# A change to a kernel

A Trainium2 kernel in raw Bass. Each change is traced through the code before it is run; then its result is given, and at the end why.

## The inputs

From the reference program:

~~~python
kernel_name = 'mk_xattn_ffn_d4_seqx_r4_a17d77'
~~~

The reference program's inputs, by name, type and shape:

~~~text
x: float32 [8, 256, 256]
ctx_1024: float32 [8, 77, 256]
fside_SxS2_0: float32 [256, 77]
L0_xattn_Wq: float32 [16, 256, 16]
L0_xattn_bq: float32 [16, 16]
L0_xattn_Wk: float32 [16, 256, 16]
L0_xattn_bk: float32 [16, 16]
L0_xattn_Wv: float32 [16, 256, 16]
L0_xattn_bv: float32 [16, 16]
L0_xattn_Wo: float32 [256, 256]
L0_xattn_bo: float32 [256]
L0_ffn_w1: float32 [1024, 256]
L0_ffn_conv_w: float32 [1024, 1, 3]
L0_ffn_conv_b: float32 [1024]
L0_ffn_w2: float32 [256, 1024]
L1_xattn_Wq: float32 [256, 256]
L1_xattn_Wk: float32 [256, 256]
L1_xattn_Wv: float32 [256, 256]
L1_xattn_Wp: float32 [256, 256]
L1_xattn_bp: float32 [256]
L1_xattn_ln_g: float32 [16]
L1_xattn_ln_b: float32 [16]
L1_ffn_in_proj_w: float32 [768, 256]
L1_ffn_in_proj_b: float32 [768]
L1_ffn_out_w: float32 [256, 256]
L1_ffn_out_b: float32 [256]
L1_ffn_gate_w: float32 [8, 256]
L1_ffn_gate_b: float32 [8]
L1_ffn_w1: float32 [8, 1024, 256]
L1_ffn_b1: float32 [8, 1024]
L1_ffn_w2: float32 [8, 256, 1024]
L1_ffn_b2: float32 [8, 256]
L1_ffn_ln1_g: float32 [256]
L1_ffn_ln1_b: float32 [256]
L1_ffn_ln2_g: float32 [256]
L1_ffn_ln2_b: float32 [256]
L2_xattn_Wq: float32 [256, 256]
L2_xattn_Wkv: float32 [256, 512]
L2_xattn_Wo: float32 [256, 256]
L2_xattn_rel_bias: float32 [32, 16]
L2_ffn_signatures_raw: float32 [64, 256]
L2_ffn_knot_values: float32 [8]
L2_ffn_temperature: float32 [1]
L2_ffn_compress_w1: float32 [256, 64]
L2_ffn_compress_b1: float32 [64]
L2_ffn_compress_w2: float32 [64, 2]
L2_ffn_compress_b2: float32 [2]
L2_ffn_spline_w1: float32 [64, 2, 16]
L2_ffn_spline_b1: float32 [64, 16]
L2_ffn_spline_w2: float32 [64, 16, 1]
L2_ffn_spline_b2: float32 [64, 1]
L2_ffn_directions: float32 [64, 256]
L2_ffn_norm_gamma: float32 [256]
L2_ffn_norm_beta: float32 [256]
L2_ffn_output_scale: float32 [1]
L3_ffn_weight: float32 [256, 256]
~~~

## The kernel

This version passes the check below. Parts that the changes do not touch are left out, as marked.

~~~python
import itertools
from contextlib import ExitStack
import numpy as np
import concourse.bass as bass
from concourse import mybir
F32 = mybir.dt.float32
BF16 = mybir.dt.bfloat16
U32 = mybir.dt.uint32
ALU = mybir.AluOpType
ACT = mybir.ActivationFunctionType
AX = mybir.AxisListType
P = 128
B = 8
S = 256
T = S // P
NT = B * T
D = 256
C = D // P
S2 = 77
H = 16
DH = D // H
HC = H // C
HB = 4
FF = 1024
FC = FF // P
E = 8
# ... lines 27 to 63 left out
    at = names.index(first)
    end = names.index(LOADS0[LOADS0.index(first) + 1]) if first != LOADS0[-1] else len(names)
    return slice(sum(PACK0[n] for n in names[:at]), sum(PACK0[n] for n in names[:end]))
class Chain:
    def __init__(self, eng, sem):
        self.eng, self.sem, self.base, self.reg, self.per, self.n = eng, sem, 0, None, 0, 0
    def begin(self, reg, per):
        self.reg, self.per, self.n = reg, per, 0
# ... lines 72 to 81 left out
    def sync(self):
# ... lines 83 to 85 left out
        self.eng.wait_ge(self.sem, value)
# ... lines 87 to 89 left out
def program(nc, pack0, pack1, pack2, x_in, ctx_in, ctxT_in, w1T_in, w2T_in, ew1_in, ew2_in, out):
    with ExitStack() as ctx:
        def sb(name, shape, dt=F32):
            return ctx.enter_context(nc.sbuf_tensor(name, shape, dt))
        def sem(name):
            return ctx.enter_context(nc.semaphore(name))
# ... lines 96 to 107 left out
        PS = ctx.enter_context(nc.psum_tensor("PS", [P, 8, 512], F32))
        assert N2 + KEEP0 <= N0, (N2 + KEEP0, N0)
        w = {}
        for tensor, pack, at in ((W0, PACK0, 0), (W1, PACK1, 0), (W0, PACK2, KEEP0)):
# ... lines 112 to 114 left out
        ident, ones, blk, iota = w["ident"], w["ones"], w["blk"], w["iota"]
        def kc(name, n):
            return w[name].rearrange("p (c n) -> p c n", c=C)
        def bank(b, n=512, at=0, parts=P):
            return PS[0:parts, b, at:at + n]
# ... lines 120 to 137 left out
        in_first, in_x, in_ctx, in_w0, in_w2, in_ffn = (sem(n) for n in ("in_first", "in_x", "in_ctx", "in_w0", "in_w2", "in_ffn"))
        stage_done = sem("stage_done")
        stage_number = {n: k + 1 for k, n in enumerate(STAGES)}
        dve_chain, pool_chain = sem("dve_chain"), sem("pool_chain")
# ... lines 142 to 155 left out
        def stage_end(eng, name):
            eng.drain().then_inc(stage_done, 1)
            eng.wait_ge(stage_done, 4 * stage_number[name])
        def stage_left(eng):
            eng.drain().then_inc(stage_done, 1)
        def stage_passed(eng, name):
            eng.wait_ge(stage_done, 4 * stage_number[name])
        var_ready, rstd_ready, z_ready = (sem(n) for n in ("var_ready", "rstd_ready", "z_ready"))
        def nth(s, i):
            return i + B * NORMS.index(s["stage"])
# ... lines 166 to 176 left out
        NCH = 10
        CHUNKS = [min(P * c, HS - P) for c in range(NCH)]
        FIRST = [at // S2 for at in CHUNKS]
# ... lines 180 to 182 left out
        for c in range(NCH):
            at, done = CHUNKS[c], (CHUNKS[c - 1] + P if c else 0)
            while done < at + P:
                h = done // S2
# ... lines 187 to 193 stand in the diff
            return t[:, at:at + KB_WORDS].rearrange("p (m w b s) -> p m w b s", m=C, w=2, b=B)
        def vb_view(t, at):
            return t[:, at:at + VB_WORDS].rearrange("p (c k b d) -> p c k b d", c=NCH, k=MAXS, b=B)
# ... lines 197 to 209 left out
        a_VB = {0: vb_view(scr, KB_WORDS), 1: vb_view(scr, 12288 - VB_WORDS), 2: vb_view(big, 0)}
# ... lines 211 to 216 left out
        def tile_buffers(cut):
            return ([cut(NCH * P).rearrange("p (c n) -> p c n", c=NCH) for _ in range(2)], cut(D),
# ... lines 219 to 221 left out
        a_PT, a_O, a_OT, a_QT = ({0: first, 1: first, 2: last} for first, last in zip(early, late))
        cut.at = C * FF + FC * D + (C * FF + FC * D) // 2 + FC * (S + 2)
# ... lines 224 to 303 left out
        def att_sp(sp, lay):
# ... lines 305 to 307 left out
            for c, k, r0, r1, h, s0, s1 in (PIECES[0::2] if lay == 0 else PIECES):
                sp.dma_start(a_VB[lay][r0:r1, c, k, :, :], a_V[lay][s0:s1, h, :, :]).then_inc(s["vb_done"], 16)
# ... lines 310 to 330 left out
        def query_vars(v, ch, j):
# ... lines 332 to 334 left out
            v.tensor_scalar(a_qvar[j % 2], a_qvar[j % 2], 1.0 / DH, EPS, ALU.mult, ALU.add).then_inc(s["qvar_ready"], 1)
# ... lines 336 to 345 left out
        def att_dve(v, ch, lay):
# ... lines 347 to 376 left out
            def normed(u):
                o3 = bank(6 + u % 2, H * (DH + 1)).rearrange("p (h d) -> p h d", h=H)
                v.wait_ge(s["o_full"], PTILE(lay, u) + 1)
                if u:
                    v.wait_ge(s["on_ready"], PTILE(lay, u))
                ch.link(v.reciprocal(a_rec, o3[:, :, DH]))
                v.tensor_tensor(a_O[lay].rearrange("p (h d) -> p h d", h=H), o3[:, :, 0:DH],
                                a_rec.unsqueeze(2).broadcast_to([P, H, DH]), ALU.mult).then_inc(s["on_ready"], 1)
            def residual(u):
                if lay != 2:
                    v.wait_ge(s["xb_ready"], SAMPLE(lay, u // T) + 1)
                v.wait_ge(s["y_full"], PTILE(lay, u) + 1)
# ... lines 389 to 402 left out
            def centered(name, wsum):
# ... lines 404 to 407 left out
                v.tensor_tensor(w3, w3, wsum.unsqueeze(2).broadcast_to([P, C * H, DH]), ALU.subtract).then_inc(s["w_centered"], 1)
            def gains():
# ... lines 410 to 412 left out
                v.tensor_scalar(a_gq[:, 1:2], w["b1"], 8.0 / DH, None, ALU.mult).then_inc(s["w_centered"], 1)
# ... lines 414 to 684 left out
        def extra_kept(a, lay, kind, j):
# ... lines 686 to 714 left out
            else:
                a.activation(a_QT[lay][j % 2], bank(b).rearrange("p (c n) -> p c n", c=C), ACT.Copy).then_inc(s["ring_free"], 1)
        def att_act(a, lay):
# ... lines 718 to 723 left out
            def exps(u):
                a.wait_ge(s["sub_ready"], PTILE(lay, u) + 1)
                a.activation(a_sc[lay][u % 3], a_sc[lay][u % 3], ACT.Exp, scale=scale).then_inc(s["p_ready"], 1)
            def probs(u, g):
                taken("p", u, g)
                n = 4 if g < 2 else 2
                a.activation(a_PT[lay][u % 2][:, 4 * g:4 * g + n, :], bank(ring_bank(lay, "p", u, g), n * P).rearrange("p (c n) -> p c n", c=n),
                             ACT.Copy).then_inc(s["ring_free"], 1)
# ... lines 732 to 745 left out
            def outs(u):
                a.wait_ge(s["ot_full"], PTILE(lay, u) + 1)
                a.activation(a_OT[lay], bank(6 + u % 2, D).rearrange("p (c n) -> p c n", c=C), ACT.Copy).then_inc(s["ot_ready"], 1)
# ... lines 749 to 754 left out
            if lay == 0:
                a.wait_ge(s["v_psum"], 6)
                a.activation(w["bo0"], bank(7, D), ACT.Copy)
                a.activation(w["bp1"], bank(7, D, D), ACT.Copy).then_inc(s["w_centered"], 1)
# ... lines 759 to 890 left out
        def att_pe(pe, lay):
# ... lines 892 to 897 left out
            def out_biases_spread():
# ... lines 899 to 903 left out
                pe.matmul(bank(7, D, D), ones[0:1, :], w["bp1"][0:1, :], start=True, stop=True).then_inc(s["v_psum"], 1)
# ... lines 905 to 908 left out
            def scores(u):
# ... lines 910 to 919 left out
                for m in range(C):
                    for r in range(4):
                        rows = slice(r * QROWS, (r + 1) * QROWS)
# ... lines 923 to 933 left out
            def outputs(u, g):
                if g == 0:
                    if u == 0:
                        pe.wait_ge(s["ring_free"], ring[(lay, "p", 0, 0)] + 1)
                        if lay != 1:
                            clocked(pe, take("p", 0, 2), 4)
# ... lines 940 to 946 left out
                    if u >= 2:
                        pe.wait_ge(s["y_done"], PTILE(lay, u) - 1)
# ... lines 949 to 956 stand in the diff
                for c in range(C):
                    ins = pe.transpose(bank(6 + u % 2, P, c * P), a_O[lay][:, c * P:(c + 1) * P], ident)
                ins.then_inc(s["ot_full"], 1)
            def projected(u):
                pe.wait_ge(s["ot_ready"], PTILE(lay, u) + 1)
                for c in range(C):
                    ins = pe.matmul(bank(6 + u % 2, D, D), a_OT[lay][:, c, :], wo[:, c, :], start=(c == 0),
                                    stop=(c == C - 1))
                ins.then_inc(s["y_full"], 1)
            if lay == 0:
# ... lines 967 to 978 left out
                clocked(pe, 6, 3)
# ... lines 980 to 983 left out
                clocked(pe, 6, 4)
                extra("q", 1)
                clocked(pe, 6, 4)
# ... lines 987 to 1006 left out
            for u in range(NT + 1):
# ... lines 1008 to 1014 left out
                if lay == 1 and u == NT:
                    pe.wait_ge(in_w2, 16)
# ... lines 1017 to 1048 left out
                if lay == 1 and u == NT:
                    pe.matmul(bank(2, D, D), ones, w["out_b"], start=True, stop=True)
                    pe.matmul(bank(3, E), ones, w["gate_b"], start=True, stop=True).then_inc(qkv["bias_psum"], 1)
# ... lines 1052 to 1136 left out
        def hidden_biases(a):
            a.wait_ge(in_ffn, IN_FFN)
            new, old = hidden_halves(f_bias), hidden_halves(w["conv_b"])
            for c in range(2):
                for r in range(2):
                    a.activation(new[c * HALF:(c + 1) * HALF, :, r, :], old[r * HALF:(r + 1) * HALF, :, c, :],
                                 ACT.Copy).then_inc(ffn0["w_ready"], 1)
# ... lines 1144 to 1401 left out
        def ffn0_act(a):
# ... lines 1403 to 1409 left out
            def normed(i):
                rows_turned(a, i)
# ... lines 1412 to 1475 left out
        def ffn0_pe(pe):
            s = ffn0
            def normed(i):
                quantized_turned(pe, i)
# ... lines 1480 to 1581 left out
        s_xT = two(lambda: cut(D).rearrange("p (c n) -> p c n", c=C))
# ... lines 1583 to 1587 left out
        x_dif = cut(4 * 2).rearrange("p (n k) -> p n k", n=4)
# ... lines 1589 to 1592 left out
        x_sel = cut(NT * E).rearrange("p (n e) -> p n e", n=NT)
        x_run = cut((NT + 1) * E).rearrange("p (n e) -> p n e", n=NT + 1)
# ... lines 1595 to 1612 left out
        e_slot = [scr[:, 0:4096], scr[:, 4096:8192], big[:, 2 * NT * D:2 * NT * D + 4096]]
# ... lines 1614 to 1628 left out
        samp = sems("samp", "row8_ready", "eb2_psum", "eb2_kept", "v_loaded", "prod_ready", "b_dve", "b_pe", "sub_ready", "exp_ready",
# ... lines 1630 to 1632 left out
        moe = sems("moe", "xT_psum", "xT_ready", "h_psum", "h_act", "h_dve", "y_psum", "y_dve", "y_sent")
        in_rows, rows_stored, last_stored = sem("in_rows"), sem("rows_stored"), sem("last_stored")
        rows_gathered = [sem(f"rows_gathered{n}") for n in range(6)]
        in_expert = [sem(f"in_expert{n}") for n in range(3)]
        norm2 = sems("norm2")
        def clocked(pe, b, n, at=0):
            size = 512 - at
            for _ in range(n):
                pe.matmul(bank(b, size, at), identb[:, :], identb[:, :].unsqueeze(1).broadcast_to([P, size // P, P]), start=True, stop=True)
# ... lines 1642 to 1663 left out
        def qkv_dve(v, ch):
# ... lines 1665 to 1676 left out
            def body(j, r, last):
# ... lines 1678 to 1687 left out
            v.tensor_copy(x_row8, ident[:, 0:E].unsqueeze(2).broadcast_to([P, E, P])).then_inc(samp["row8_ready"], 1)
# ... lines 1689 to 1692 left out
        def qkv_pool(g):
# ... lines 1694 to 1696 left out
            def body(j, r, last):
# ... lines 1698 to 1702 left out
        def qkv_act(a):
            s = qkv
            a.sem_inc(s["zT_ready"], 2)
            def transposed(j, r):
                a.wait_ge(s["zT_psum"], j + 3)
                a.activation(q_zT[r], bank(5 * r).rearrange("p (c n) -> p c n", c=C), ACT.Copy).then_inc(s["zT_ready"], 1)
            def body(j, r, last):
# ... lines 1710 to 1715 left out
            a.activation(w["out_b"], bank(2, D, D), ACT.Copy).then_inc(s["bias_ready"], 1)
            transposed(0, 0)
            qkv_samples(a, body)
        def qkv_pe(pe):
# ... lines 1720 to 1729 left out
            def body(j, r, last):
# ... lines 1731 to 1743 left out
            clocked(pe, 6, 3)
            qkv_samples(pe, body)
        UNITS = T * B
        BATCHES = [(0, 4), (4, 8), (8, 11), (11, 14), (14, 16)]
# ... lines 1748 to 1751 left out
        ON_PE = [u for u in range(UNITS) if u % 4 and u > 2]
        def turns(us, u):
# ... lines 1754 to 1759 stand in the diff
        SCATTERED = {8: (0,), 9: (1,), 10: (2,), 11: (3,), 12: (4,), 13: (5, 6, 7), 14: (8,), 15: (9, 10), 17: (11, 12, 13), 19: (14, 15)}
        TAKES = [it for it in range(1, LAST + 1) if it <= UNITS or batch_at(it, 3) is not None or batch_at(it, 4) is not None]
        def half_of(m, a):
            return m.rearrange("p (b a) d -> p a b d", a=T)[:, a, :, :]
        V_PSUM = PS[:, 0:4, :].rearrange("p b (r h d) -> p (b r) h d", r=2, h=H)
        LG_AT, RANK_AT, TOTAL_AT = D, D + UNITS * E, D + UNITS * E + 4 * E
# ... lines 1766 to 1772 stand in the diff
        bias_taken = sem("bias_taken")
        rel4 = zeros[:, 0:4 * H]
        def bias_tables_sp(sp):
            first = {name: sum(list(PACK1.values())[:n]) for n, name in enumerate(PACK1)}
# ... lines 1777 to 1784 left out
        def bias_products(pe, n, b):
            t, k0, kn = BIAS_PARTS[n]
            for k in range(k0, k0 + kn, 4):
                at = t * P + (S2 - 1) - k
                kg = min(4, k0 + kn - k)
                ins = pe.matmul(bank(b, kg * H, (k - k0) * H), w["onehot"][0:kg * BUCKETS, at:at + P], rel4[0:kg * BUCKETS, 0:kg * H],
                                start=True, stop=True)
            ins.then_inc(at_["w_centered"], 1)
        def bias_kept(a, n, b):
            t, k0, kn = BIAS_PARTS[n]
            a.wait_ge(at_["w_centered"], 5 + n + 1)
            a.activation(BIAS2[:, t, :, k0:k0 + kn], bank(b, kn * H).rearrange("p (k h) -> p h k", h=H),
                         ACT.Copy).then_inc(bias_taken, 1)
        def samp_dve(v, ch):
            s = samp
            def scores(u):
# ... lines 1801 to 1803 left out
                if u in ON_PE:
                    v.wait_ge(s["b_pe"], turns(ON_PE, u))
                    raw = bank(7, H * B).rearrange("p (t h) -> p h t", h=H)
                else:
                    if u:
                        v.wait_ge(s["prod_ready"], u + turns(ON_PE, u))
                    v.tensor_reduce(sc.rearrange("p h t -> p t h"), s_prod[u % 2].rearrange("p (t h d) -> p t h d", t=B, h=H),
                                    AX.X, ALU.add).then_inc(s["b_dve"], 1)
                    v.wait_ge(s["b_dve"], turns(ON_DVE, u))
# ... lines 1813 to 1821 left out
            def values(u):
                p = s_SC[u % 2].rearrange("p (h t) -> p t h", h=H).unsqueeze(3).broadcast_to([P, B, H, DH])
                v.wait_ge(s["v_loaded"], 4 * (u // B) + 4)
                if u >= 2:
                    v.wait_ge(s["d_psum"], u - 1)
                v.tensor_tensor(s_vprod[u % 2].rearrange("p (t h d) -> p t h d", t=B, h=H), V_PSUM, p,
                                ALU.mult).then_inc(s["vprod_ready"], 1)
            def measured(u):
                y = bank(6, D)
                ch.link(v.bn_stats(s_stats[u % 2], y))
                v.bn_aggr(s_mv[u % 2], s_stats[u % 2]).then_inc(s["var_ready"], 1)
                v.wait_ge(s["var_ready"], u + 1)
                if u >= 2:
                    v.wait_ge(s["x1_ready"], u - 1)
                v.scalar_tensor_tensor(out=s_yg[u % 2], in0=y, scalar=s_mv[u % 2][:, 0:1], in1=w["ln1g"],
                                       op0=ALU.subtract, op1=ALU.mult).then_inc(s["y_taken"], 1)
            def normed(u):
                v.wait_ge(s["rstd_ready"], u + 1)
                v.wait_ge(s["y_taken"], turns(TAKES, u + 1))
                v.scalar_tensor_tensor(out=m_X1[:, tile_of(u), :], in0=s_yg[u % 2], scalar=s_rstd[u % 2], in1=w["ln1b"],
                                       op0=ALU.mult, op1=ALU.add).then_inc(s["x1_ready"], 1)
            def logits_read(q, last_read):
                a, b = BATCHES[q]
                lg = bank(6, (b - a) * E, LG_AT + E * a).rearrange("p (n e) -> p n e", e=E)
                ins = v.tensor_tensor(x_lg[:, 0:b - a, :], lg, w["gate_b"].unsqueeze(1).broadcast_to([P, b - a, E]), ALU.add)
                if last_read:
                    ins.then_inc(s["y_taken"], 1)
                    v.wait_ge(s["y_taken"], turns(TAKES, b + 2))
                else:
                    ch.link(ins)
            def picked(q):
                a, b = BATCHES[q]
                n = b - a
                for i in range(n):
                    ch.inc(v.max(x_top[:, i, :], x_lg[:, i, :]))
                ch.sync()
                for i in range(n):
                    ch.inc(v.max_index(x_idx[:, i, :], x_top[:, i, :], x_lg[:, i, :]))
                v.tensor_tensor(x_dif[:, 0:n, :], x_top[:, 0:n, 0:2], x_top[:, 0:n, 0:1].broadcast_to([P, n, 2]),
                                ALU.subtract).then_inc(s["top_ready"], 1)
                ch.sync()
                ch.link(v.tensor_copy(x_idf[:, 0:n, :], x_idx[:, 0:n, 0:2]))
                idf = x_idf[:, 0:n, :].rearrange("p n k -> p (n k)").unsqueeze(2).broadcast_to([P, 2 * n, E])
                ch.link(v.tensor_tensor(x_picks[:, 0:2 * n * E].rearrange("p (g e) -> p g e", e=E),
                                        iota[:, 0:E].unsqueeze(1).broadcast_to([P, 2 * n, E]), idf, ALU.is_equal))
                pick4 = x_picks[:, 0:2 * n * E].rearrange("p (n k e) -> p n k e", n=n, k=2)
                ch.link(v.tensor_tensor(x_sel[:, a:b, :], pick4[:, :, 0, :], pick4[:, :, 1, :], ALU.add))
                for u in range(a, b):
                    ins = v.tensor_tensor(x_run[:, u + 1, :], x_run[:, u, :], x_sel[:, u, :], ALU.add)
                    if u < b - 1:
                        ch.link(ins)
                ins.then_inc(s["sel_ready"], 1)
                v.wait_ge(s["sel_ready"], q + 1)
            def shared(q):
                a, b = BATCHES[q]
                v.wait_ge(s["texp_ready"], q + 1)
                ch.link(v.tensor_reduce(x_sum[:, 0:b - a], x_dif[:, 0:b - a, :], AX.X, ALU.add))
                ch.link(v.reciprocal(x_sum[:, 0:b - a], x_sum[:, 0:b - a]))
                ch.link(v.tensor_tensor(SHARE[:, a:b, :], x_dif[:, 0:b - a, :],
                                        x_sum[:, 0:b - a].unsqueeze(2).broadcast_to([P, b - a, 2]), ALU.mult))
            def slots(q, last_read):
                a, b = BATCHES[q]
                n = b - a
                pick4 = x_picks[:, 0:2 * n * E].rearrange("p (n k e) -> p n k e", n=n, k=2)
                base4 = x_bases[:, 0:2 * n * E].rearrange("p (n k e) -> p n k e", n=n, k=2)
                ranks = bank(6, n * E, RANK_AT).rearrange("p (n e) -> p n e", e=E)
                ins = v.tensor_tensor(base4, pick4, ranks.unsqueeze(2).broadcast_to([P, n, 2, E]), ALU.mult)
                if last_read:
                    ins.then_inc(s["y_taken"], 1)
                    v.wait_ge(s["y_taken"], turns(TAKES, b + 3))
                else:
                    ch.link(ins)
                ch.link(v.tensor_reduce(x_ranks[:, 0:2 * n], x_bases[:, 0:2 * n * E].rearrange("p (g e) -> p g e", e=E), AX.X, ALU.add))
                ch.link(v.scalar_tensor_tensor(out=x_ranks[:, 0:2 * n], in0=x_idf[:, 0:n, :].rearrange("p n k -> p (n k)"),
                                               scalar=float(B * S), in1=x_ranks[:, 0:2 * n], op0=ALU.mult, op1=ALU.add))
                v.tensor_copy(SLOT[:, 2 * a:2 * b], x_ranks[:, 0:2 * n]).then_inc(s["slot_ready"], 1)
            def counted():
# ... lines 1899 to 1902 left out
                ch.inc(v.tensor_copy(GROUPS[:, 3 * E:3 * E + 1], groups[:, LAST_EXPERT:E]))
# ... lines 1904 to 1914 left out
            q1 = m_Q[:, tile_of(1):tile_of(1) + 1, :].broadcast_to([P, B, D])
            v.tensor_tensor(s_prod[1].rearrange("p (t d) -> p t d", t=B), q1, half_of(m_K, 0), ALU.mult).then_inc(s["prod_ready"], 1)
# ... lines 1917 to 1937 stand in the diff
                if it + 1 < UNITS:
                    probs(it + 1)
                if it < 2:
# ... lines 1941 to 1948 stand in the diff
            def product(u):
                if u >= 2:
                    g.wait_ge(s["b_dve"], turns(ON_DVE, u - 2))
                    if turns(ON_PE, u - 2):
                        g.wait_ge(s["b_pe"], turns(ON_PE, u - 2))
                q = m_Q[:, tile_of(u):tile_of(u) + 1, :].broadcast_to([P, B, D])
                k = half_of(m_K, u // B)
                if u in ON_PE:
                    by_d = s_prod[u % 2].rearrange("p (d t h) -> p t h d", t=B, h=H)
                    q4, k4 = (m.rearrange("p t (h d) -> p t h d", h=H) for m in (q, k))
                    for ds in (slice(0, DH // 2), slice(DH // 2, DH)):
# ... lines 1960 to 1965 left out
            def scattered(u):
                g.wait_ge(s["slot_ready"], 1 + [a <= u < b for a, b in BATCHES].index(True))
# ... lines 1968 to 1971 left out
            for it in range(LAST + 1):
                if it + 2 < UNITS:
# ... lines 1974 to 1977 left out
                    product(it + 2)
                if 1 <= it <= UNITS:
# ... lines 1980 to 1989 stand in the diff
                if h:
                    a.wait_ge(s["vprod_ready"], B)
                for b in range(4):
                    a.activation(bank(b).rearrange("p (t d) -> p t d", t=2), half_of(m_V, h)[:, 2 * b:2 * b + 2, :],
                                 ACT.Copy).then_inc(s["v_loaded"], 1)
            def exps(u):
                a.wait_ge(s["sub_ready"], u + 1)
                a.activation(s_SC[u % 2], s_SC[u % 2], ACT.Exp, scale=DH ** -0.5).then_inc(s["exp_ready"], 1)
            values_loaded(0)
            for n, b in enumerate(EB2_BANKS):
# ... lines 2000 to 2032 stand in the diff
            def products_summed(u):
                pe.wait_ge(s["prod_ready"], u + turns(ON_PE, u) - 1)
                if turns(ON_PE, u) > 1:
                    pe.wait_ge(s["sub_ready"], ON_PE[turns(ON_PE, u) - 2] + 1)
                prod = s_prod[u % 2].rearrange("p (d n) -> p d n", d=DH)
                for d in range(DH):
                    if d == DH // 2:
                        pe.wait_ge(s["prod_ready"], u + turns(ON_PE, u))
                    ins = pe.matmul(bank(7, H * B), ident, prod[:, d, :], start=(d == 0), stop=(d == DH - 1))
                ins.then_inc(s["b_pe"], 1)
            def values_summed(u):
                pe.wait_ge(s["vprod_ready"], u + 1)
                if u:
                    pe.wait_ge(s["cT_ready"], u)
                vp = s_vprod[u % 2].rearrange("p (t d) -> p t d", t=B)
                half = P // 2
                for c in range(C):
                    for t in range(B):
                        for r in range(2):
                            rows = slice(r * half, (r + 1) * half)
                            for k in range(2):
                                at = c * P + k * half
                                ins = pe.matmul(PS[k * half:(k + 1) * half, SUM_BANKS[r], SUM_AT + c * half:SUM_AT + (c + 1) * half],
                                                vp[rows, t, at:at + half], ident[rows, rows], start=(t == 0), stop=(t == B - 1))
                ins.then_inc(s["d_psum"], 1)
            def turned(u):
                pe.wait_ge(s["x1_ready"], u + 1)
                if u:
                    pe.wait_ge(s["xT_ready"], u)
                for c in range(C):
                    ins = pe.transpose(bank(XT_BANK[u], P, c * P), m_X1[:, tile_of(u), c * P:(c + 1) * P], ident)
                ins.then_inc(s["xT_psum"], 1)
            def ranked(q):
                pe.wait_ge(s["sel_ready"], q + 1)
                us = slice(*BATCHES[q])
                n = BATCHES[q][1] - BATCHES[q][0]
                flat = lambda m: m.rearrange("p n e -> p (n e)")
                pe.matmul(bank(6, n * E, RANK_AT), w["before"], flat(x_sel[:, us, :]), start=True, stop=False)
                ins = pe.matmul(bank(6, n * E, RANK_AT), ones, flat(x_run[:, us, :]), start=False, stop=True)
                if q == len(BATCHES) - 1:
                    ins = pe.matmul(bank(6, E, TOTAL_AT), ones, x_run[:, UNITS, :], start=True, stop=True)
                return ins
            def based(u):
                pe.matmul(bank(6, D), ident, m_Z[:, tile_of(u), :], start=True, stop=False)
            def projected(u):
                for k in range(C):
                    ins = pe.matmul(bank(6, D), s_cT[u % 2][:, k, :], out_w[:, k, :], start=False, stop=(k == C - 1))
                return ins
            def gated(u):
                pe.wait_ge(s["xT_ready"], u + 1)
                for k in range(C):
                    ins = pe.matmul(bank(6, E, LG_AT + E * u), s_xT[u % 2][:, k, :], gate_w[:, k, :], start=(k == 0), stop=(k == C - 1))
                return ins
            pe.wait_ge(s["row8_ready"], 1)
            for b in EB2_BANKS:
                if b == 4:
                    pe.wait_ge(qkv["v_evac"], T + NT)
# ... lines 2090 to 2093 left out
            for n in range(EARLY_BIAS):
                pe.wait_ge(s["eb2_kept"], n + 1)
                bias_products(pe, n, BIAS_BANKS[n])
# ... lines 2097 to 2147 stand in the diff
            return table[bass.ds(n * G, G), :].rearrange("(t p) d -> p t d", p=P)
        def weights_load(eng, e, slot):
# ... lines 2150 to 2155 stand in the diff
                sp.wait_ge(moe["xT_psum"], n + 1)
                sp.dma_start(e_x, rows_of(xg_dram, n + ahead)).then_inc(in_rows, 16)
            moe_experts(sp, body, row_groups=range(E))
            end = sp.value_load(GROUPS[0:1, 2 * E - 1:2 * E], min_val=1, max_val=MAX_GROUPS)
            sp.wait_ge(moe["xT_psum"], end + 1)
            sp.dma_start(e_x, xg_dram[0:G, :].rearrange("(t p) d -> p t d", p=P)).then_inc(in_rows, 16)
        def moe_pe(pe):
            s = moe
            def transpose_rows(n):
                pe.wait_ge(in_rows, 16 * n + 16)
                for t in range(GT):
                    for c in range(C):
                        ins = pe.transpose(bank(0, P, c * G + t * P), e_x[:, t, c * P:(c + 1) * P], ident)
                ins.then_inc(s["xT_psum"], 1)
            def body(n, slot, e, ahead):
                pe.wait_ge(in_expert[slot], 32 * (e // 3) + 32)
                pe.wait_ge(s["xT_ready"], n + 1)
                for f in range(FC):
                    pe.wait_ge(s["h_dve"] if f % 2 else s["h_act"], n * HALFC + f // 2 + HALFC - 1)
                    for k in range(C):
                        ins = pe.matmul(bank(1 + f % 4, G), e_w1[slot][:, k, f * P:(f + 1) * P], e_xT[:, k, :],
# ... lines 2177 to 2180 left out
                for t in range(GT):
                    for f in range(FC):
                        if t == 0:
                            pe.wait_ge(s["h_dve"] if f % 2 else s["h_act"], n * HALFC + f // 2 + HALFC + 1)
# ... lines 2185 to 2193 stand in the diff
        def moe_act(a):
            s = moe
            a.sem_inc(s["h_act"], HALFC)
            a.sem_inc(last_stored, 16)
            def transposed(n):
                a.wait_ge(s["xT_psum"], n + 2)
                a.activation(e_xT, bank(0, C * G).rearrange("p (c n) -> p c n", c=C), ACT.Copy).then_inc(s["xT_ready"], 1)
            def body(n, slot, e, ahead):
                for f in range(0, FC, 2):
                    a.wait_ge(s["h_psum"], n * FC + f + 1)
                    a.activation(e_h[:, f, :], bank(1 + f % 4, G), ACT.Relu, bias=moe_bias(e, f)).then_inc(s["h_act"], 1)
                transposed(n + 1)
# ... lines 2206 to 2214 stand in the diff
            v.sem_inc(s["y_dve"], 1)
            def ordered():
# ... lines 2217 to 2237 left out
            v.wait_ge(samp["slot_ready"], len(BATCHES) + 1)
            for e in range(E):
                first = v.value_load(GROUPS[0:1, e:e + 1], min_val=0, max_val=MAX_GROUPS)
                if e < LAST_EXPERT:
# ... lines 2242 to 2253 left out
        def moe_pool(g):
# ... lines 2255 to 2263 left out
            g.wait_ge(samp["slot_ready"], len(BATCHES) + 1)
# ... lines 2265 to 2333 left out
        def last_sent(eng):
            stores = eng.value_load(GROUPS[0:1, 3 * E:3 * E + 1], min_val=1, max_val=MAX_GROUPS)
            eng.wait_ge(last_stored, 16 * stores + 16)
            eng.sem_inc(moe["y_sent"], 1)
# ... lines 2338 to 2389 left out
        PARTS = ((0, 8), (8, 12), (12, 16))
        LATE = (8, 16)
        COMP_AT = 300
        def signatures_dve(v, ch):
            s = route
            v.wait_ge(in_w2, 32)
            raw = w["sig"][0:NTILES, :]
            ch.inc(v.tensor_scalar(r_q, raw, 0.3, None, ALU.is_gt))
            ch.link(v.tensor_scalar(r_ql, raw, -0.3, None, ALU.is_lt))
            v.tensor_tensor(r_q, r_q, r_ql, ALU.subtract).then_inc(s["sig_ready"], 1)
            v.wait_ge(s["sig_psum"], 1)
# ... lines 2401 to 2440 left out
        def last_hidden_kept(a):
            a.wait_ge(route["hlast_psum"], 1)
            a.activation(r_h[:, (B - 1) * S:B * S], bank(3, S, 0, COMP), ACT.Copy).then_inc(at_["ring_free"], 1)
# ... lines 2444 to 2454 left out
        def gate_exp(a, part):
# ... lines 2456 to 2458 left out
            a.activation(sc, sc, ACT.Exp, scale=-1.0).then_inc(gates["exp_ready"], 1)
# ... lines 2460 to 2512 left out
        def onehots_kept(a, half, scaled, b):
            a.wait_ge(tail["o_psum"], 2 * half + scaled + 1)
            a.activation((b_osT if scaled else b_oT)[:, 4 * half:4 * half + 4, :],
                         bank(b).rearrange("p (i n) -> p i n", i=4), ACT.Copy).then_inc(tail["o_ready"], 1)
# ... lines 2517 to 2610 left out
        def last_weights_act(a):
            a.wait_ge(qkv["bias_psum"], 2)
            a.activation(h_w3T, bank(0).bitcast(BF16)[:, 0:C * D].rearrange("p (c n) -> p c n", c=C), ACT.Copy)
            a.activation(h_row, bank(1, D), ACT.Copy).then_inc(tail["wT_ready"], 1)
# ... lines 2615 to 2755 left out
        def tail_act(a):
            s = tail
            def normed(kind, i, z, src):
                rstd_, nmr_ = b_ln[kind][3], b_ln[kind][5]
                a.wait_ge(s["rstd_ready"], b_rstd[kind, i])
                if i:
                    a.wait_ge(*at(kind + "_psum", i))
                for t in range(T):
                    ins = a.activation(z[:, t, :], src(t), ACT.Identity, bias=nmr_[:, t:t + 1], scale=rstd_[:, t:t + 1])
                ins.then_inc(s[kind + "z_ready"], 1)
            def turned(kind, i):
                a.wait_ge(*at(kind + "_psum", i + 1))
                if kind == "f" and i:
                    a.wait_ge(*at("sums_ready", i))
                a.activation(c_zT if kind == "c" else f3_zT, bank(2 if kind == "c" else 6).rearrange("p (c n) -> p c n", c=C),
                             ACT.Copy).then_inc(s[kind + "_ready"], 1)
            onehots_kept(a, 0, 1, 2)
            for j in range(B + 2):
# ... lines 2774 to 2781 left out
                if 1 <= j < B:
                    a.activation(rows(j - 1), bank(4).rearrange("p (t d) -> p t d", t=T), ACT.Copy).then_inc(s["x2_ready"], 1)
# ... lines 2784 to 2790 left out
                if 0 <= j - 2 < B:
# ... lines 2792 to 2798 left out
                    if j == B:
                        a.activation(rows(B - 1), bank(4).rearrange("p (t d) -> p t d", t=T), ACT.Copy).then_inc(s["x2_ready"], 1)
                    a.wait_ge(*at("qT_psum", i + 1))
                    a.activation(h_qT, bank(3, S, S).bitcast(BF16).rearrange("p (c s) -> p c s", c=C),
                                 ACT.Copy).then_inc(s["qT_ready"], 1)
# ... lines 2804 to 2913 left out
        def _(sp):
# ... lines 2915 to 2935 left out
            sp.dma_start(W1[:, :], pack1).then_inc(in_w2, 16)
            sp.wait_ge(stage_done, 4 * 3)
            sp.dma_start(CTX[:, :, :], ctx_in.rearrange("b s d -> s b d")).then_inc(in_ctx, 16)
            sp.wait_ge(in_w2, 16)
            bias_tables_sp(sp)
            sp.dma_start(W0[:, KEEP0:KEEP0 + N2], pack2).then_inc(in_w2, 16)
# ... lines 2942 to 2990 left out
        def _(pe):
# ... lines 2992 to 3002 left out
            stage_left(pe)
            samp_pe(pe)
            stage_left(pe)
            moe_pe(pe)
            stage_left(pe)
            pe.wait_ge(in_w2, 32)
            values_made(pe, 2, 0, VALUE_BANKS[0])
            stage_passed(pe, "moe")
            norm2_pe(pe)
            att_pe(pe, 2)
# ... lines 3013 to 3055 left out
def kernel(**inputs):
# ... lines 3057 to 3074 left out
    parts1 = dict(
        before=np.triu(np.ones((P, P), np.float32), 1),
        in_w=_rows(a["L1_ffn_in_proj_w"].T), in_b=_row(a["L1_ffn_in_proj_b"]),
        out_w=_rows(a["L1_ffn_out_w"].T), out_b=_row(a["L1_ffn_out_b"]),
        gate_w=_rows(a["L1_ffn_gate_w"].T), gate_b=_row(a["L1_ffn_gate_b"]),
# ... lines 3080 to 3095 left out
    arrays = dict(
# ... lines 3097 to 3099 left out
        ew1_in=a["L1_ffn_w1"].transpose(0, 2, 1).reshape(E, C, P, FF).transpose(0, 2, 1, 3).reshape(E, P, C * FF),
        ew2_in=a["L1_ffn_w2"].transpose(0, 2, 1).reshape(E, FC, P, D).transpose(0, 2, 1, 3).reshape(E, P, FC * D))
# ... lines 3102 to 3110 left out
~~~

## The check

Each version is built for the chip and then run in the instruction-level simulator with its race detector on. The run must end, and the outputs must be finite and agree with the reference within bounds. A version can fail by a data race, a semaphore race, a deadlock, NaN or inf, wrong values, a read of memory that it has not written, or a refusal by the build. The simulator fills memory that was never written with NaN and refuses most reads of bytes that still belong to an earlier tile. The race detector takes semaphore waits and drains, with what follows from them, as order. Queue order serves between TensorE's matmuls and transposes, except in the row-tile case below; on another engine it does not order a compute instruction's write after an earlier compute instruction's read, whatever the distance. It also counts as data races, when nothing orders them, two engines on one PSUM bank and 32-partition quadrant, reads included; two matmuls from different row tiles of one tiling mode into one bank and quadrant; and two Pool instructions in which different Q7 cores both read or both write the same 16 partitions, the cores being counted from each operand's start partition. A wait on an engine's compute instruction covers its earlier compute instructions. Most reads of SBUF or PSUM bytes last written under another tensor's name are refused, padding included.

## Change 1, to the kernel above

~~~diff
--- before.py
+++ after.py
@@ -187,7 +187,7 @@
                 end = min((h + 1) * S2, at + P)
                 PIECES.append((c, h - FIRST[c], done - at, end - at, h, done - h * S2, end - h * S2))
                 done = end
-        QROWS = 32
+        QROWS, OUT_COLS = 32, 64
         KB_WORDS, VB_WORDS, V_WORDS = C * 2 * B * S2, NCH * MAXS * B * (DH + 1), H * B * (DH + 1)
         F_END = 3 * C * FF + FC * (S + 2) + FC * 3 * P
         def kb_view(t, at):
@@ -949,8 +949,10 @@
                 pe.wait_ge(s["ring_free"], ring[(lay, "p", u, g)] + 1)
                 for c in range(4 * g, 4 * g + (4 if g < 2 else 2)):
                     n = SLOTS[c]
-                    ins = pe.matmul(bank(6 + u % 2, n * (DH + 1), FIRST[c] * (DH + 1)), a_PT[lay][u % 2][:, c, :],
-                                    a_VB[lay][:, c, 0:n, u // T, :], start=(c == 0), stop=(c == NCH - 1), skip_group_check=True)
+                    at = FIRST[c] * (DH + 1)
+                    for k in range(0, P, OUT_COLS):
+                        ins = pe.matmul(PS[k:k + OUT_COLS, 6 + u % 2, at:at + n * (DH + 1)], a_PT[lay][u % 2][:, c, k:k + OUT_COLS],
+                                        a_VB[lay][:, c, 0:n, u // T, :], start=(c == 0), stop=(c == NCH - 1), skip_group_check=True)
                 return ins
             def turned(u):
                 pe.wait_ge(s["on_ready"], PTILE(lay, u) + 1)
@@ -1754,6 +1756,7 @@
             return len([k for k in us if k <= u])
         ON_DVE = [u for u in range(UNITS) if u not in ON_PE]
         LAST = UNITS + 3
+        LAST_BATCH = len(BATCHES) - 1
         def batch_at(it, lag):
             ends = [b - 1 for a, b in BATCHES]
             return ends.index(it - lag) if it - lag in ends else None
@@ -1766,7 +1769,6 @@
         BIAS_PARTS = [(t, k0, min(32, S2 - k0)) for t in range(T) for k0 in range(0, S2, 32)]
         BIAS_BANKS = (6, 7, 0, 1, 2, 3)
         EARLY_BIAS = 2
-        BIAS_IN = {UNITS + 1: 2, UNITS + 3: 3}
         EB2_BANKS = (6, 7, 5, 4)
         SUM_BANKS, SUM_AT = (4, 5), 256
         XT_BANK = [5] * (UNITS - 3) + [3] * 3
@@ -1917,21 +1919,18 @@
             scores(0)
             probs(0)
             v.sem_inc(s["row8_ready"], 1)
-            for it in range(LAST + 1):
-                if it < UNITS:
-                    values(it)
+            for it in range(UNITS):
+                values(it)
                 if it + 1 < UNITS:
                     scores(it + 1)
-                if UNITS <= it <= UNITS + 1:
-                    normed(it - 2)
                 if it:
                     v.wait_ge(s["y_full"], it)
                 q_slot, q_pick = batch_at(it, 4), batch_at(it, 3)
                 if q_slot is not None:
-                    slots(q_slot, it > UNITS)
+                    slots(q_slot, False)
                 if q_pick is not None:
-                    logits_read(q_pick, it > UNITS)
-                if 1 <= it <= UNITS:
+                    logits_read(q_pick, False)
+                if it:
                     measured(it - 1)
                 if q_pick is not None:
                     picked(q_pick)
@@ -1941,8 +1940,23 @@
                     v.sem_inc(s["row8_ready"], 1)
                 if q_pick is not None:
                     shared(q_pick)
-                if 2 <= it < UNITS:
+                if it >= 2:
                     normed(it - 2)
+            normed(UNITS - 2)
+            v.wait_ge(s["y_full"], UNITS)
+            logits_read(LAST_BATCH - 1, False)
+            picked(LAST_BATCH - 1)
+            measured(UNITS - 1)
+            v.wait_ge(s["y_full"], UNITS + 1)
+            slots(LAST_BATCH - 1, True)
+            normed(UNITS - 1)
+            shared(LAST_BATCH - 1)
+            v.wait_ge(s["y_full"], UNITS + 2)
+            logits_read(LAST_BATCH, True)
+            picked(LAST_BATCH)
+            shared(LAST_BATCH)
+            v.wait_ge(s["y_full"], UNITS + 3)
+            slots(LAST_BATCH, True)
             counted()
         def samp_pool(g):
             s = samp
@@ -1980,10 +1994,6 @@
                     rstd_of(it - 1)
                 for u in SCATTERED.get(it, ()):
                     scattered(u)
-                if it == UNITS:
-                    g.wait_ge(s["b_pe"], len(ON_PE))
-                    g.wait_ge(s["b_dve"], len(ON_DVE))
-                    weights_load(g, 0, 0)
         def samp_act(a):
             s = samp
             def values_loaded(h):
@@ -2000,33 +2010,43 @@
                 a.wait_ge(s["eb2_psum"], n + 1)
                 a.activation(e_b2[:, (b - 4) * 512:(b - 3) * 512], bank(b), ACT.Copy).then_inc(s["eb2_kept"], 1)
             exps(0)
+            def turned_kept(x):
+                a.wait_ge(s["xT_psum"], x + 1)
+                a.activation(s_xT[x % 2], bank(XT_BANK[x], D).rearrange("p (c n) -> p c n", c=C), ACT.Copy).then_inc(s["xT_ready"], 1)
+            def shares(q):
+                n = BATCHES[q][1] - BATCHES[q][0]
+                a.wait_ge(s["top_ready"], q + 1)
+                a.activation(x_dif[:, 0:n, :], x_dif[:, 0:n, :], ACT.Exp).then_inc(s["texp_ready"], 1)
             for n in range(EARLY_BIAS):
                 bias_kept(a, n, BIAS_BANKS[n])
-            for it in range(LAST + 1):
+            for it in range(UNITS + 1):
                 u, x = it - 1, it - 3
                 if it >= 3:
                     a.wait_ge(s["y_full"], it - 2)
-                if 0 <= u < UNITS:
+                if u >= 0:
                     a.wait_ge(s["d_psum"], u + 1)
                     sums = PS[:, SUM_BANKS[0]:SUM_BANKS[1] + 1, SUM_AT:SUM_AT + P]
                     a.activation(s_cT[u % 2].rearrange("p c (r n) -> p c r n", r=2), sums.rearrange("p r (c n) -> p c r n", c=C),
                                  ACT.Copy).then_inc(s["cT_ready"], 1)
-                if 0 <= x < UNITS:
-                    a.wait_ge(s["xT_psum"], x + 1)
-                    a.activation(s_xT[x % 2], bank(XT_BANK[x], D).rearrange("p (c n) -> p c n", c=C), ACT.Copy).then_inc(s["xT_ready"], 1)
+                if x >= 0:
+                    turned_kept(x)
                 if it + 1 == B:
                     values_loaded(1)
                 if it + 1 < UNITS:
                     exps(it + 1)
                 q = batch_at(it, 3)
-                if q is not None:
-                    n = BATCHES[q][1] - BATCHES[q][0]
-                    a.wait_ge(s["top_ready"], q + 1)
-                    a.activation(x_dif[:, 0:n, :], x_dif[:, 0:n, :], ACT.Exp).then_inc(s["texp_ready"], 1)
-                if it in BIAS_IN:
-                    bias_kept(a, BIAS_IN[it], BIAS_BANKS[BIAS_IN[it]])
-            for n in range(EARLY_BIAS + len(BIAS_IN), len(BIAS_PARTS)):
-                bias_kept(a, n, BIAS_BANKS[n])
+                if q is not None and it < UNITS:
+                    shares(q)
+            a.wait_ge(s["y_full"], UNITS - 1)
+            turned_kept(UNITS - 2)
+            shares(LAST_BATCH - 1)
+            bias_kept(a, 2, BIAS_BANKS[2])
+            a.wait_ge(s["y_full"], UNITS)
+            turned_kept(UNITS - 1)
+            bias_kept(a, 3, BIAS_BANKS[3])
+            shares(LAST_BATCH)
+            bias_kept(a, 4, BIAS_BANKS[4])
+            bias_kept(a, 5, BIAS_BANKS[5])
         def samp_pe(pe):
             s = samp
             out_w, gate_w = kc("out_w", D), kc("gate_w", E)
@@ -2097,51 +2117,57 @@
             pe.wait_ge(s["eb2_kept"], 4)
             clocked(pe, 4, 16)
             pe.wait_ge(bias_taken, EARLY_BIAS)
-            for it in range(LAST + 1):
+            for it in range(UNITS + 1):
                 u, x, q = it - 1, it - 3, batch_at(it, 4)
-                if it >= UNITS and x < UNITS:
+                if it >= UNITS:
                     turned(x)
                 if it:
-                    if turns(TAKES, it - 1):
+                    if it > 1:
                         pe.wait_ge(s["y_taken"], turns(TAKES, it - 1))
-                    if u < UNITS:
-                        if q is None:
-                            based(u)
-                        pe.wait_ge(s["cT_ready"], u + 1)
-                if q is not None and it < UNITS:
+                    if q is None:
+                        based(u)
+                    pe.wait_ge(s["cT_ready"], u + 1)
+                if q is not None:
                     pe.wait_ge(s["xT_ready"], x)
                     clocked(pe, 5, 9)
                 if 0 <= x < UNITS - 3:
                     turned(x)
-                if it in BIAS_IN:
-                    bias_products(pe, BIAS_IN[it], BIAS_BANKS[BIAS_IN[it]])
                 if it:
                     if q is not None:
                         ins = ranked(q)
-                    if 0 <= u < UNITS:
-                        if q is not None:
-                            based(u)
-                        ins = projected(u)
-                    if 0 <= x < UNITS:
+                        based(u)
+                    ins = projected(u)
+                    if x >= 0:
                         ins = gated(x)
                     ins.then_inc(s["y_full"], 1)
                 if it < UNITS:
                     values_summed(it)
                 if it + 2 in ON_PE:
                     products_summed(it + 2)
-            for n in range(EARLY_BIAS + len(BIAS_IN), len(BIAS_PARTS)):
-                bias_products(pe, n, BIAS_BANKS[n])
+            turned(UNITS - 2)
+            bias_products(pe, 2, BIAS_BANKS[2])
+            gated(UNITS - 2)
+            ranked(LAST_BATCH - 1).then_inc(s["y_full"], 1)
+            bias_products(pe, 3, BIAS_BANKS[3])
+            turned(UNITS - 1)
+            gated(UNITS - 1).then_inc(s["y_full"], 1)
+            bias_products(pe, 4, BIAS_BANKS[4])
+            pe.wait_ge(s["y_taken"], turns(TAKES, UNITS + 1))
+            ranked(LAST_BATCH).then_inc(s["y_full"], 1)
+            bias_products(pe, 5, BIAS_BANKS[5])
             pe.sem_inc(moe["xT_psum"], 1)
-            clocked(pe, 4, 20)
+            clocked(pe, 4, 40)
             pe.wait_ge(bias_taken, len(BIAS_PARTS))
         HALFC = FC // 2
         assert T * E * B <= 2048
         LAST_EXPERT = E - 1
-        def moe_experts(eng, body, row_groups=()):
+        def moe_experts(eng, body, row_groups=(), begin=None):
             for e in range(E):
                 first = eng.value_load(GROUPS[0:1, e:e + 1], min_val=0, max_val=MAX_GROUPS)
                 last = eng.value_load(GROUPS[0:1, E + e:E + e + 1], min_val=1, max_val=MAX_GROUPS)
                 ahead = eng.value_load(GROUPS[0:1, 2 * E + e:2 * E + e + 1], min_val=0, max_val=AHEAD_MAX) if e in row_groups else None
+                if begin is not None and e == 0:
+                    begin(0)
                 with eng.Fori(first, last) as n:
                     body(n, e % 3, e, ahead)
         def rows_of(table, n):
@@ -2150,6 +2176,9 @@
             eng.dma_start(e_slot[slot][:, 0:2048], ew1_in[e]).then_inc(in_expert[slot], 16)
             eng.dma_start(e_slot[slot][:, 2048:4096], ew2_in[e]).then_inc(in_expert[slot], 16)
         def moe_sp(sp):
+            sp.wait_ge(samp["b_pe"], len(ON_PE))
+            sp.wait_ge(samp["b_dve"], len(ON_DVE))
+            weights_load(sp, 0, 0)
             sp.wait_ge(samp["slot_ready"], len(BATCHES) + 1)
             def body(n, slot, e, ahead):
                 sp.wait_ge(rows_moved, 16 * 2 * NT)
@@ -2185,9 +2214,8 @@
                         ins = pe.matmul(bank(5 + t, D), e_h[:, f, t * P:(t + 1) * P], e_w2[slot][:, f, :],
                                         start=(f == 0), stop=(f == FC - 1))
                     ins.then_inc(s["y_psum"], 1)
-            transpose_rows(0)
             pe.wait_ge(samp["slot_ready"], len(BATCHES) + 1)
-            moe_experts(pe, body)
+            moe_experts(pe, body, begin=transpose_rows)
         def moe_bias(e, f):
             eb1 = w["eb1"].rearrange("p (e f) -> p e f", e=E)
             return eb1[:, bass.ds(e, 1), f:f + 1].rearrange("p e f -> p (e f)")
@@ -2206,9 +2234,8 @@
                 if e == LAST_EXPERT:
                     a.wait_ge(s["y_dve"], n + 2)
                     a.dma_start(rows_of(yg_dram, n + ahead), e_y).then_inc(last_stored, 16)
-            transposed(0)
             a.wait_ge(samp["slot_ready"], len(BATCHES) + 1)
-            moe_experts(a, body, row_groups=(LAST_EXPERT,))
+            moe_experts(a, body, row_groups=(LAST_EXPERT,), begin=transposed)
         def moe_dve(v, ch):
             s = moe
             v.sem_inc(s["h_dve"], HALFC)
~~~

### Trace

1. The diff, in order.
- `QROWS, OUT_COLS = 32, 64`: new name.
- `outputs`: each value matmul becomes two, on output partitions 0-63 and 64-127 of bank `6 + u % 2`.
- `LAST_BATCH` = 4; `BIAS_IN` removed.
- `samp_dve`: loop cut to `range(UNITS)`, tail unrolled. Semaphores y_full, y_taken, x1_ready, sel_ready, slot_ready; bank 6.
- `samp_pool`: the b_pe and b_dve waits and `weights_load(g, 0, 0)` removed.
- `samp_act`: `turned_kept` and `shares` factored out, tail unrolled; banks 0-3.
- `samp_pe`: loop cut to `range(UNITS + 1)`, tail unrolled; banks 3, 6 and bias banks 0-3; `clocked(pe, 4, 40)`.
- `moe_experts` gains `begin`; `moe_sp` waits b_pe and b_dve and loads the slot 0 weights; PE and ACT move row group 0 behind the slot_ready wait.

2. Does the split value matmul keep its accumulation? Stationary is `a_PT[...][:, c, k:k+64]`, K = 128, M = 64; the output starts at partition 0 or 64. At c = 0 the k = 0 matmul has start and clears quadrants 0-1; the k = 64 one clears quadrants 2-3. The Trainium skill's PSUM page states that the cleared region is the bank times the quadrants written, so neither clears the other. Later chunks have start False, and columns not yet written overwrite as before. Both matmuls use all 128 rows, so no different row tiles meet. `at` is local to `outputs`. The returned `ins` is the last on PE, and matmuls complete in order. Legal and ordered.

3. Constants. Batch ends are 3, 7, 10, 13, 15. Lag 3 gives it = 6, 10, 13, 16, 18; lag 4 gives 7, 11, 14, 17, 19. With 1..16 included, TAKES is 1..19, so `turns(TAKES, k)` = k. The change from `if turns(TAKES, it - 1)` to `if it > 1` is the same test.

4. DVE loop. At it = 0: `values(0)`, `scores(1)`. At it = 6: y_full 6, `logits_read(0, False)`, `measured(5)` takes y_taken to 6, then `picked(0)`, `shared(0)`, `normed(4)`. At it = 15: `values(15)`, y_full 15, `measured(14)` takes y_taken to 15, `normed(13)` takes x1_ready to 14. All lags agree with the former loop.

5. DVE tail. `normed(14)` waits y_taken 15, satisfied, and raises x1_ready to 15. Then y_full 16, `logits_read(3, False)`, `picked(3)` (sel_ready 4), `measured(15)` (y_taken 16). Then y_full 17, `slots(3, True)` takes y_taken to 17 and waits b + 3 = 17. `normed(15)` gives x1_ready 16, then `shared(3)`. y_full 18, `logits_read(4, True)` takes y_taken to 18 and waits 18. y_full 19, `slots(4, True)` takes y_taken to 19. The counts are reachable. One order is new: `picked(3)` now precedes `measured(15)`.

6. PE loop trip it = 16: `turned(13)`, wait y_taken 15, `based(15)`, wait cT_ready 16, `projected(15)`, `gated(13)`, y_full 16. q is `batch_at(16, 4)` = None. Same as before.

7. PE tail against the former it = 17. Formerly: `turned(14)`, then `pe.wait_ge(s["y_taken"], 16)`, bias part 2, `ranked(3)`, `gated(14)`, y_full 17. Now: `turned(14)`, `bias_products(pe, 2, ...)`, `gated(14)`, `ranked(3)`, with no y_taken wait. Does something else order the bank 6 writes after the DVE reads of bank 6?

8. DVE readers of bank 6 after y_full 16: `logits_read(3)` reads `bank(6, ..., LG_AT + E*a)`; `measured(15)` reads `y = bank(6, D)` in `bn_stats` and `scalar_tensor_tensor`. PE writer: `gated(14)` writes `bank(6, E, LG_AT + E*14)`. Its waits:
- `turned(14)`: x1_ready 15, raised by `normed(14)`, which DVE issues before both readers; xT_ready 14, an ACT increment for unit 13.
- `bias_products` prints no wait.
- `gated(14)`: xT_ready 15, from `turned_kept(14)`, which follows y_full 15 and xT_psum 15. ACT's earlier trip 16 waits y_full 14, d_psum 16 and xT_psum 14; the `exps` waits concern units up to 15, whose scores are done before `normed(14)`.
None leads back to `logits_read(3)` or `measured(15)`. The write of `gated(14)` is therefore unordered with both reads. The columns differ, but the bank and all four quadrants are the same, which is a bank conflict.

9. Does the next matmul do better? `ranked(3)` waits sel_ready 4, raised by `picked(3)`. That covers `logits_read(3)` but not `measured(15)`, which now follows it. RANK_AT lies in bank 6, so this is a second unordered pair. The first to come after `measured(15)` is `turned(15)`, through x1_ready 16, and that is later on PE.

10. Bias part 2 writes bank 0, which `values(15)` reads as V_PSUM. x1_ready 15 follows `values(15)` on DVE, so the wait in `turned(14)` covers it. Bank 3 for `turned(14)` is covered likewise; its former ACT read, for unit 13, is covered by xT_ready 14.

11. `gated(15)` against `slots(3)`: x1_ready 16 is raised after slots, so it is ordered. `ranked(4)` waits y_taken 18, after `logits_read(4)`. Bias part 5 writes bank 3 after `gated(15)` has waited xT_ready 16, so ACT's read is done.

12. Deadlock? ACT: `turned_kept(14)` needs xT_psum 15; `shares(3)` needs top_ready 4 from `picked(3)`, which needs only y_full 16. `bias_kept(2)` follows PE's part 2. `turned_kept(15)` needs x1_ready 16, which needs y_full 17, which needs sel_ready 4. `shares(4)` needs top_ready 5 after y_full 18. No cycle.

13. MoE. SP waits for b_pe and b_dve, so the product buffers have been read before slot 0 is filled; other occupants of `scr` are in lines left out. PE and ACT both run `begin(0)` before their loops. ACT waits xT_psum 2, which is the added 1 plus the transposes. SP's first row load is in the body in `moe_sp`, behind the slot_ready wait.

14. Ranking. The unordered PE write by `gated(14)` into bank 6 beside the DVE reads in `logits_read(3)` and `measured(15)` exists on every schedule, because the y_taken 16 wait is gone and no other chain replaces it. No earlier fault or hang was found. The forecast is a data race on PSUM bank 6.

Verdict before the run: it fails with a data race (chance of passing: 4 in 100).

### Result

The version failed with a data race.

~~~text
PsumBankConflict: PSUM bank conflict (core 0): PE WRITE(PS) and the earlier DVE READ(PS) both use PSUM bank 6, partitions 0-31, and nothing orders them: the earlier instruction is DVE instruction #901 and engine PE is only synchronized with DVE instructions through #900.
Prior Instruction I-13048 : DVE TensorTensor wait:S[samp_y_full]>=16 out=[dt.float32@scr_set+10036:[[12288, 128], [1, 24]]] in=[dt.float32@PS_set+3416:[[4096, 128], [1, 24]], dt.float32@W1_set+3216:[[4916, 128], [0, 3], [1, 8]]] op=AluOpType.add  update:S[dve_chain]++1
Current Instruction I-8653 :  PE Matmult wait:S[samp_xT_ready]>=15 out=[dt.float32@PS_set+3440:[[4096, 128], [1, 8]]] in=[dt.float32@W1_set+3200:[[4916, 128], [1, 8]], dt.float32@scr_set+8992:[[12288, 128], [1, 128]]] start_tensor_calc=True stop_tensor_calc=False tile_size=(128, 128) tile_position=(0, 0) 
~~~

## Trying a fix

Steps 7 and 8 found it: DVE #901, waiting `samp_y_full` 16, is the `logits_read(3)` add on bank 6; the PE Matmult waiting `samp_xT_ready` 15 is `gated(14)`. The dropped `y_taken` 16 wait must return there, also covering `measured(15)` for `ranked(3)`.

~~~diff
--- before.py
+++ after.py
@@ -2147,4 +2147,5 @@
             turned(UNITS - 2)
             bias_products(pe, 2, BIAS_BANKS[2])
+            pe.wait_ge(s["y_taken"], turns(TAKES, UNITS))
             gated(UNITS - 2)
             ranked(LAST_BATCH - 1).then_inc(s["y_full"], 1)
~~~

`measured(15)` raises `y_taken` to 16 after both bank 6 readers, so the wait orders `gated(14)` and `ranked(3)` after them. It needs only `y_full` 16, already posted, so no cycle arises; the increment to 17 follows `y_full` 17, hence this wait. Before `ranked(4)` the wait counts 17, not 18, but `sel_ready` 5 covers `logits_read(4)`. The remaining risk is a hidden fault in the moved slot 0 load or the MoE start, partly left out. Chance of passing: 84 in 100.

The patched version stopped with an error in the simulator.

~~~text
RuntimeError: Attempt to update semaphore #226 in_expert0 in software dma but it must start at 0 and instead its value is 32
~~~

### A second try, on top of the first

The run gets past the bank 6 conflict, so the first fault is gone and one that it hid shows. The message says that a software DMA updates `in_expert0` for the first time when it already holds 32. In change 1, `moe_sp` calls `weights_load(sp, 0, 0)`: two DMAs issued from SP, each adding 16 to `in_expert[0]`, which makes that 32. The next load of slot 0, likely expert 3 from `moe_pool`, whose lines are left out, is a software DMA on the same semaphore. Formerly `samp_pool` issued the first load too, so the count began at 0. A repair needs one kind of issuer per semaphore. A separate semaphore would also change the counts of every waiter, some perhaps left out, so the load returns to Pool with its two waits.

~~~diff
--- before.py
+++ after.py
@@ -1995,4 +1995,8 @@
                 for u in SCATTERED.get(it, ()):
                     scattered(u)
+                if it == UNITS:
+                    g.wait_ge(s["b_pe"], len(ON_PE))
+                    g.wait_ge(s["b_dve"], len(ON_DVE))
+                    weights_load(g, 0, 0)
         def samp_act(a):
             s = samp
@@ -2178,7 +2182,4 @@
             eng.dma_start(e_slot[slot][:, 2048:4096], ew2_in[e]).then_inc(in_expert[slot], 16)
         def moe_sp(sp):
-            sp.wait_ge(samp["b_pe"], len(ON_PE))
-            sp.wait_ge(samp["b_dve"], len(ON_DVE))
-            weights_load(sp, 0, 0)
             sp.wait_ge(samp["slot_ready"], len(BATCHES) + 1)
             def body(n, slot, e, ahead):
~~~

`in_expert[0]` is again raised from 0 by Pool alone, and PE's count of 32 for expert 0 still holds. The waits on `b_pe` and `b_dve` keep the load behind the last reads of `s_prod`; both counts are reached by unit 15, before the unrolled tail, so Pool cannot block it. The split matmuls, the tails and `begin` stay. What remains is a hidden fault in the MoE start or later. Chance of passing: 88 in 100.

The patched version passed the check.

The run confirms both repairs together; the patched version was not run on a chip. The wait cures the bank 6 race and could also stand before `bias_products(pe, 2, BIAS_BANKS[2])`, so "must return there" is too strong. Try 2's "every waiter" is false: PE waits on `in_expert[slot]`, and slots 1 and 2 keep theirs. Its expert 3 load from `moe_pool` is a guess, since those lines are left out. "One kind of issuer per semaphore" is stricter than the message, which asks only that `in_expert0` be 0 when the first software DMA updates it. Given up: SP's issue of the slot 0 load.

## Why change 1 failed

The Trainium skill's PSUM page gives the rule: two engines on one bank and 32-partition quadrant collide even on disjoint columns. If the accesses overlap in time, a chip raises `PSUM_COLLISION` and the read may return wrong data, so it can be harmed too. Before the change, trip 17 waited `turns(TAKES, it - 1)`, value 16, before ranks and gates.

The second rule is in the Trainium skill's DMA page: a DMA's semaphore is dedicated and stands at 0 at its first DMA use. The message applies this to the first software DMA on `in_expert0`, which the two DMAs from SP had already raised to 32. Before the change, slot 0's first load came from Pool itself.

The trace in hindsight. Step 8 decided it and named the exact pair; step 7 found the lost wait of 16. False: step 11, "`ranked(4)` waits y_taken 18". The code waits `turns(TAKES, UNITS + 1)`, which is 17; the order after `logits_read(4)` comes from sel_ready 5 in `picked(4)`, so its conclusion stands. Step 5's "One order is new" is false too: `normed(15)` and `shared(3)` formerly ran before `slots(3)` and now run after it, on which step 11 itself relies for `gated(15)`. Step 9's second pair, `ranked(3)` against `measured(15)`, is sound by the code but no message named it; the restored wait orders it as well. Step 13 rested partly on left-out lines and did not examine slot 0's `in_expert` increments moving from Pool to SP; the first try's run showed that this was a fault too. The split value matmul of step 2 stands in the patched version, which passed.

To carry over. When a PE loop's last trips are unrolled, list each wait the loop body made, and for every PSUM write check that some remaining wait follows the other engine's latest earlier read or write of that bank and quadrant, whatever the columns. When a DMA moves to another issuing engine, check also which engine makes the later increments of its semaphore, and that the semaphore is 0 when the first software DMA updates it.
